# A change to a kernel

A Trainium2 kernel in raw Bass. Each change is traced through the code before it is run; then its result is given, and at the end why.

## The inputs

From the reference program:

~~~python
kernel_name = 'mk_xattn_ffn_d1_seqx_r2_d386d2'
~~~

The reference program's inputs, by name, type and shape:

~~~text
x: float32 [1, 4096, 512]
ctx_2048: float32 [1, 3202, 1024]
mask_BxS2_if0: int32 [1, 3202]
L0_xattn_W_in: float32 [512, 512]
L0_xattn_b_in: float32 [512]
L0_xattn_g_res: float32 [512]
L0_xattn_g_init: float32 [1024]
L0_ffn_w1: float32 [512, 2048]
L0_ffn_b1: float32 [2048]
L0_ffn_w2: float32 [2048, 512]
L0_ffn_b2: float32 [512]
~~~

## The kernel

This version passes the check below. Parts that the changes do not touch are left out, as marked.

~~~python
import math
from contextlib import ExitStack
import concourse.bass as bass
from concourse import mybir
ALU = mybir.AluOpType
ACT = mybir.ActivationFunctionType
F32 = mybir.dt.float32
F32R = mybir.dt.float32r
BF16 = mybir.dt.bfloat16
I32 = mybir.dt.int32
U32 = mybir.dt.uint32
P = 128
S, D, HID = 4096, 512, 2048
CTX, DG = 3202, 1024
TI = 4
GR = P * TI
NG = S // GR
NT = S // P
K = D // P
M = HID // P
XR = 16
SR = 4
R = 4
BLK = P * R
HIST = 16
HP = HIST // R
NB = 7
NA = 2
STEP = BLK - HIST
# ... lines 30 to 32 left out
STORED = 16
MJ = 26
WCH = 8
WC = 2048
# ... lines 37 to 41 left out
B_COEF = math.exp(-0.001)
CREDIT = 2
ONE = 1
def wait_apart(engine, sem, value):
    engine.wait_ge(sem, value)
    engine.nop(nofuse=True)
class Tally:
# ... lines 49 to 54 left out
    def looped(self, i, first, per):
        self.entered, self.per = self.n, per
        self.base = (i - first) * per
# ... lines 58 to 61 left out
def xattn_ffn(nc, x, ctx, mask, w_in, b_in, g_res, g_init, w1, b1, w2, b2, out):
# ... lines 63 to 70 left out
    table = nc.dram_tensor("scan_table", [NB * STEP, D], F32, kind="Internal").ap()
    es = ExitStack()
    with es:
        def sb(name, shape, dt=F32):
            return es.enter_context(nc.sbuf_tensor(name, shape, dt))
# ... lines 76 to 78 left out
        KB = 1024
        SLAB = HEAD + (16 + 8 + 8 + 8 + 2 + 8 + 8 + 8 + 4) * KB
        slab = sb("slab", [P, SLAB // 4])
# ... lines 82 to 94 left out
        xt_hi = place("xt_hi", [P, K, GR], F32R, 8 * KB)
        xt_lo = place("xt_lo", [P, K, GR], F32R, 8 * KB)
        win_hi = place("win_hi", [P, K, D], F32R, offset=w_lo_at + 6 * WC * 4)
        win_lo = place("win_lo", [P, K, D], F32R, offset=w_lo_at + 7 * WC * 4)
# ... lines 99 to 107 left out
        cl = place("cl", [P, R, D], F32, 8 * KB)
# ... lines 109 to 112 left out
        oh_p = place("oh_p", [P, MJ, P], BF16, offset=w_hi_at + 5 * WC * 4)
        win_raw = place("win_raw", [P, K, D], F32, offset=w_hi_at + 4 * WC * 4)
        early_at = [x_next_at]
        def early(name, shape, dt=F32):
            t = place(name, shape, dt, offset=early_at[0])
            n = 2 if dt == BF16 else 4
            for v in shape[1:]:
                n *= v
            early_at[0] += -(-n // 32) * 32
            assert early_at[0] <= x_next_at + 8 * KB
            return t
        oh_q = early("oh_q", [P, MJ, NT], BF16)
        ch_all = place("ch_all", [P, R, D], F32, offset=x_cur_at)
        cl_next = place("cl_next", [P, R, D], F32, offset=w_lo_at + 5 * WC * 4)
        ch_next = place("ch_next", [P, R, D], F32, offset=w_hi_at)
        def xa(t):
            return (xa_odd if t // 8 % 2 else xa_even)[:, t % 8, :]
        b_in_b = sb("b_in_b", [P, D])
        b2_b = sb("b2_b", [P, D])
        g_init_b = sb("g_init_b", [P, D])
        ident = sb("ident", [P, P])
        tri = early("tri", [P, P])
# ... lines 135 to 141 stand in the diff
        st_a = sb("st_a", [P, 2, 6])
        mv_a = sb("mv_a", [P, XR, 2])
        va_a = sb("va_a", [P, 2])
        ra = sb("ra", [P, XR])
        mr_a = sb("mr_a", [P, 2])
        na_bias = sb("na_bias", [P, XR])
        st_b = sb("st_b", [P, TI, 6])
        mv_b = sb("mv_b", [P, TI, 2])
        va_b = sb("va_b", [P, TI])
        rb = sb("rb", [P, TI])
        ss_h = sb("ss_h", [P, R])
        ss_l = sb("ss_l", [P, R])
        ss_h_next = sb("ss_h_next", [P, R])
# ... lines 155 to 160 stand in the diff
        cum_f = early("cum_f", [P, 3, MJ])
        one_row = early("one_row", [P, MJ])
        cum_i = early("cum_i", [P, 3, MJ], I32)
        ia = early("ia", [P, MJ], I32)
        ib = early("ib", [P, MJ], I32)
# ... lines 166 to 173 stand in the diff
        plug_f = early("plug_f", [P, NG, TI])
        plug = sb("plug", [P, NT], I32)
        idx = sb("idx", [P, TI], I32)
        def bank(name):
            return es.enter_context(nc.psum_tensor(name, [P, 512], F32))
        t_bank = [bank(f"t_bank{i}") for i in range(2)]
        h_bank = [bank(f"h_bank{i}") for i in range(2)]
        acc = [bank(f"acc{i}") for i in range(TI)]
        first_bank = [t_bank[0], t_bank[1], acc[2]]
        p_bank = [acc[0], acc[1], h_bank[1]]
# ... lines 184 to 188 left out
        x1_stored = [sem(f"x1_stored{i}") for i in range(SR)]
# ... lines 190 to 196 left out
        table_stored = sem("table_stored")
# ... lines 198 to 204 left out
        onehots = sem("onehots")
# ... lines 206 to 229 left out
        rc_ready = sem("rc_ready")
        scaled = sem("scaled")
# ... lines 232 to 248 left out
        def _(sp):
            sp.dma_start(xa(0), x_v[0, :, 0, :]).then_inc(xa_loaded[0], 16)
            for i in range(2):
                c = slice(i * D // 2, (i + 1) * D // 2)
                sp.dma_start(win_raw[:, :, c], win_v[:, :, c]).then_inc(win_loaded[i], 16)
            wait_apart(sp, mask_cleared, 1)
            full = CTX // MJ
            sp.dma_start(mask_i[0:full, :], mask_v[0:full * MJ].rearrange("(p j) -> p j", j=MJ)).then_inc(mask_loaded, 16)
            sp.dma_start(mask_i[full:full + 1, 0:CTX - full * MJ],
                         mask_v[full * MJ:CTX].rearrange("(p j) -> p j", p=1)).then_inc(mask_loaded, 16)
            def load_tile(t):
                sp.dma_start(xa(t), x_v[t // TI, :, t % TI, :]).then_inc(xa_loaded[t % XR], 16)
            def load_first_rows(dst, cols, loaded):
                p = ZEROS // R
                n = R - ZEROS % R
                sp.dma_start(dst[p:p + 1, R - n:R, :], ctx_v[0:n, cols].rearrange("(p j) d -> p j d", p=1))\
                    .then_inc(loaded, 16)
                sp.dma_start(dst[p + 1:P, :, :], ctx_v[n:BLK - ZEROS, cols].rearrange("(p j) d -> p j d", j=R))\
                    .then_inc(loaded, 16)
            def block_rows(b):
                return ctx_v[bass.ds(block_start(b), BLK), :].rearrange("(p j) d -> p j d", j=R)
            def load_low_half(b):
                sp.dma_start(cl[:], block_rows(b)[:, :, 0:D]).then_inc(cl_loaded, 16)
            def load_high_half(b, j):
                wait_apart(sp, sq_done, R * b + j - 1)
                sp.dma_start(ch[:, j % 2, :], block_rows(b)[:, j, D:DG]).then_inc(ch_loaded[j % 2], 16)
            def store_block(b, src):
                wait_apart(sp, block_ready, b + 1)
                sp.dma_start(table[bass.ds(STEP * b, STEP), :].rearrange("(p j) d -> p j d", j=R),
                             src[HP:P, :, :]).then_inc(table_stored, 16)
            def load_w1(q):
                c = slice(q * D, (q + 1) * D)
                sp.dma_start(w_raw[:, 0:K, c], w1_v[:, :, c]).then_inc(w1_loaded[q], 16)
            def load_w2(c):
                sp.dma_start(w_raw[:, 4 + c, :].rearrange("p (m n) -> p m n", m=4), w2_v[c, :, :, :])\
                    .then_inc(w2_loaded[c], 16)
            def store_x1(t):
                wait_apart(sp, acc_read, t + 1)
                sp.dma_start(x1_dram[t // TI, :, t % TI, :], xa(t)).then_inc(x1_stored[t % SR], 16)
            def wait_x1(t):
                wait_apart(sp, x1_stored[t % SR], 16 * (t // SR + 1))
            sp.sem_inc(table_stored, STORED)
            for t in range(1, 8):
                load_tile(t)
            wait_apart(sp, zeroed, 2)
            load_first_rows(ch_all, slice(D, DG), ch_all_loaded)
            load_tile(8)
            load_first_rows(cl, slice(0, D), cl_loaded)
            load_tile(9)
            sp.dma_start(ch_next[:], block_rows(1)[:, :, D:DG]).then_inc(ch_next_loaded, 16)
            sp.dma_start(cl_next[:], block_rows(1)[:, :, 0:D]).then_inc(cl_next_loaded, 16)
            for t in range(NT):
                if t > 0:
                    store_x1(t - 1)
                if t + 10 < NT:
# ... lines 304 to 333 stand in the diff
            def group(g, scan, more, prep):
                if scan:
                    b = NA + g
                    load_high_half(b, 2)
                    load_high_half(b, 3)
                if prep:
                    wait_apart(sp, x_cur_ready, g + 1)
                    sp.dma_start(x_next[:], x1_dram[g + 1, :, :, :]).then_inc(x_next_loaded, 16)
                if scan:
                    store_block(b, cl)
                if more:
                    wait_apart(sp, table_stored, STORED + 16 * (NA + g + 1))
                    load_high_half(NA + g + 1, 0)
                    load_high_half(NA + g + 1, 1)
                    load_low_half(NA + g + 1)
                for i in range(TI):
                    wait_apart(sp, acc_read, NT + TI * g + i + 1)
                    sp.dma_start(out_v[g, :, i, :], x_cur[:, i, :]).then_inc(out_stored, 16)
            with sp.Fori(0, NB - NA - 1) as g:
                group(g, True, True, True)
            group(NB - NA - 1, True, False, True)
            with sp.Fori(NB - NA, NG - 1) as g:
                group(g, False, False, True)
            group(NG - 1, False, False, False)
            wait_apart(sp, out_stored, 16 * TI * NG)
            wait_apart(sp, table_stored, STORED + 16 * NB)
        @block.gpsimd
        def _(pool):
            own = Tally(pool_self)
            def step(ins):
                wait_apart(pool, pool_self, own.inc(ins))
# ... lines 365 to 374 left out
            pool.iota(iota_p[:], [[1, P]], base=0, channel_multiplier=0,
                      allow_small_or_imprecise_dtypes=True).then_inc(consts_made, 1)
            pool.memset(neg_half[:], -0.5).then_inc(pool_self, 1)
            own.n += 1
            def band_part(q):
                step(pool.affine_select(out=band[:], in_=band[:], compare_op=ALU.not_equal, fill=A ** (R * q),
                                        base=q + 1, pattern=[[-1, P]], channel_multiplier=1))
            def scales(t0, n):
                u = slice(t0 % XR, t0 % XR + n)
                wait_apart(pool, mv_a_ready, t0 + n)
                step(pool.tensor_scalar(va_a[:, 0:n], mv_a[:, u, 1], 1.0 + RMS_EPS, LN_EPS * RMS_EPS, ALU.mult, ALU.add))
                step(pool.tensor_tensor(ra[:, u], va_a[:, 0:n], neg_half[:, 0:n], ALU.pow))
                step(pool.tensor_tensor(mr_a[:, 0:n], mv_a[:, u, 0], ra[:, u], ALU.mult))
                pool.tensor_scalar(na_bias[:, u], mr_a[:, 0:n], -1.0, 1.0, ALU.mult, ALU.mult).then_inc(ra_ready, n)
            def low_w1(q, k, high_ready):
                pool.wait_ge(w_hi_done, high_ready)
                r = slice(q * D, (q + 1) * D)
                pool.tensor_tensor(w_lo[:, k, r], w_raw[:, k, r], w_hi[:, k, r].bitcast(F32),
                                   ALU.subtract).then_inc(w1_ready, 1)
            def low_w2(c, q, high_ready):
                pool.wait_ge(w_hi_done, high_ready)
# ... lines 396 to 407 stand in the diff
            def gather_indices(g):
                step(pool.tensor_copy(idx[:], plug[:, bass.ds(TI * g, TI)]))
            def add_bias(i):
                step(pool.tensor_tensor(x_next[:, i, :], x_next[:, i, :], b_in_b[:], ALU.add))
            def add_context(g, i, blocks):
                rows = table[0:STEP * blocks, :]
                pool.indirect_dma_start(x_next[:, i, :], None, rows, bass.IndirectOffsetOnAxis(
                    ap=idx[:, i:i + 1].bitcast(U32), axis=0), compute_op=ALU.add).then_inc(gathered[i], 16)
            def group_scale(g):
                wait_apart(pool, mv_b_ready, TI * (g + 1))
                step(pool.tensor_scalar(va_b[:], mv_b[:, :, 1], LN_EPS, 1.0, ALU.add, ALU.mult))
# ... lines 419 to 479 stand in the diff
                if prep:
                    gather_indices(g + 1)
                    pool.wait_ge(x_next_loaded, 16 * (g + 2))
                    for i in range(TI):
                        add_bias(i)
                if first:
                    for q in range(4):
                        low_w2(2, q, 6)
                if prep:
                    blocks = NA + g + 1 if scan else NB
                    wait_apart(pool, table_stored, STORED + 16 * blocks)
                    for i in range(TI):
                        add_context(g + 1, i, blocks)
                    group_scale(g + 1)
            for g in range(NB - NA):
                group(g, True, True)
            with pool.Fori(NB - NA, NG - 1) as g:
                own.looped(g, NB - NA, 1 + TI + 1)
                group(g, False, True)
            own.left(NG - 1 - (NB - NA))
            group(NG - 1, False, False)
        @block.scalar
        def _(act):
# ... lines 503 to 506 left out
            def load_w1(q):
                c = slice(q * D, (q + 1) * D)
                act.dma_start(w_raw[:, 0:K, c], w1_v[:, :, c]).then_inc(w1_loaded[q], 16)
# ... lines 510 to 512 left out
            def high_w1(q):
                c = slice(q * D, (q + 1) * D)
                act.wait_ge(w1_loaded[q], 16)
                act.activation(w_hi[:, 0:K, c], w_raw[:, 0:K, c], ACT.Copy).then_inc(w_hi_done, 1)
            def high_w2(c):
                act.wait_ge(w2_loaded[c], 16)
                act.activation(w_hi[:, 4 + c, :], w_raw[:, 4 + c, :], ACT.Copy).then_inc(w_hi_done, 1)
# ... lines 520 to 522 left out
            def tile_norm(t):
# ... lines 524 to 527 left out
                act.activation(n_rows[:, t % TI, :], xa(t), ACT.Identity, bias=na_bias[:, u:u + 1],
                               scale=ra[:, u:u + 1]).then_inc(n_ready, 1)
            def tile_high(t):
                act.wait_ge(t_done, t + 1)
                if t >= HB:
                    act.wait_ge(h_used, t - HB + 1)
                act.activation(h_hi[:, t % HB, :], first_bank[t % 3][:], ACT.Copy).then_inc(t_hi, 1)
            def squares(j, high, rows, sum_h, sum_l):
# ... lines 536 to 547 stand in the diff
                               ACT.Copy).then_inc(t_hi, 1)
            tile_norm(0)
            act.wait_ge(g_res_loaded, 16)
            for k in range(K):
                act.wait_ge(win_t, k + 1)
                act.activation(win_hi[:, k, :], acc[k][:], ACT.Copy, scale=g_res_c[:, k:k + 1]).then_inc(win_hi_done, 1)
            tile_high(0)
            tile_norm(1)
            for v, src in ((g_init_b, g_init[0:D]), (b_in_b, b_in), (b2_b, b2)):
                act.dma_start(v[:], src.rearrange("(a n) -> a n", a=1).to_broadcast([P, D])).then_inc(small_loaded, 16)
            act.dma_start(b1_c[:], b1.rearrange("(m p) -> p m", p=P),
                          allow_slow_non_contiguous=True).then_inc(small_loaded, 16)
            tile_high(1)
            tile_norm(2)
            for t in range(NT):
                if t + 2 < NT:
# ... lines 564 to 575 stand in the diff
                        act.wait_ge(cl_loaded, 32)
                    squares(t - 5, ch_all[:, t - 5, :], cl, ss_h, ss_l)
                if 9 <= t <= 12:
                    if t == 9:
# ... lines 580 to 597 stand in the diff
                    transposed_high(0, 0)
                    transposed_high(0, 1)
                if t == 31:
                    transposed_high(0, 2)
                    transposed_high(0, 3)
            act.wait_ge(small_loaded, 16 * 4)
            def group(g, scan, prep):
                first = isinstance(g, int) and g == 0
                for m in range(M):
                    act.wait_ge(ffn1_done, M * g + m + 1)
                    if prep and m == M - 1:
                        transposed_high(g + 1, 0)
                        transposed_high(g + 1, 1)
                    act.wait_ge(h_used, NT + M * g + m - HB + 1)
# ... lines 612 to 626 stand in the diff
                        if m == 7:
                            for j in range(SR):
                                act.wait_ge(x1_stored[j], 16 * NT // SR)
                            high_w2(2)
                        if m == 8:
                            high_w1(3)
                        if m == 10:
                            high_w2(3)
# ... lines 635 to 638 left out
            with act.Fori(1, NB - NA) as g:
                own.looped(g, 1, R)
                group(g, True, True)
            own.left(NB - NA - 1)
            with act.Fori(NB - NA, NG - 1) as g:
# ... lines 644 to 646 left out
        def _(pe):
            pe.wait_ge(consts_made, 4)
            for k in range(K):
                pe.wait_ge(win_loaded[k // 2], 16)
                for c in range(K):
                    ins = nc.tensor.transpose(acc[k][:, c * P:(c + 1) * P], win_raw[:, c, k * P:(k + 1) * P], ident[:])
                ins.then_inc(win_t, 1)
            def transpose_first(t):
                pe.wait_ge(n_ready, t + 1)
                if t >= 3:
                    pe.wait_ge(t_lo, t - 2)
                elif t == 2:
                    pe.wait_ge(win_lo_done, K)
                for k in range(K):
                    ins = nc.tensor.transpose(first_bank[t % 3][:, k * P:(k + 1) * P],
                                              n_rows[:, t % TI, k * P:(k + 1) * P], ident[:])
                ins.then_inc(t_done, 1)
            def split_product(dst, a_hi, a_lo, b_hi, b_lo, first, final):
                nc.tensor.matmul(dst, a_hi, b_hi, start=first, stop=False)
                nc.tensor.matmul(dst, a_hi, b_lo, start=False, stop=False)
                return nc.tensor.matmul(dst, a_lo, b_hi, start=False, stop=final)
            def project(t):
                pe.wait_ge(t_lo, t + 1)
                if t >= 3:
                    pe.wait_ge(acc_read, t - 2)
                for k in range(K):
                    c = slice(k * P, (k + 1) * P)
                    if t == 0:
                        pe.wait_ge(win_hi_done, k + 1)
                        pe.wait_ge(win_lo_done, k + 1)
                    ins = split_product(p_bank[t % 3][:], h_hi[:, t % HB, c], h_lo[:, t % HB, c],
                                        win_hi[:, k, :], win_lo[:, k, :], k == 0, k == K - 1)
                ins.then_inc(h_used, 1)
            def carry(b, rows, dst):
                pe.wait_ge(l3_ready, b + 1)
                nc.tensor.matmul(dst, band[:], rows[:, R - 1, :], start=True, stop=True).then_inc(carried, 1)
# ... lines 683 to 685 left out
            def count_positions():
                pe.wait_ge(onehots, 3)
                for j in range(MJ):
                    ins = nc.tensor.matmul(h_bank[0][:, 0:NT], oh_p[:, j, :], oh_q[:, j, :], start=(j == 0), stop=(j == MJ - 1))
                ins.then_inc(counted, 1)
            def count_before():
                pe.wait_ge(cnt_ready, 1)
                nc.tensor.matmul(h_bank[0][:, 64:64 + NG], tri[:], row_tot[:], start=True, stop=True)
                nc.tensor.matmul(h_bank[0][:, 96:96 + NG], ones[:], row_tot[:], start=True, stop=True).then_inc(cnt_summed, 1)
            def transpose_second(g, i):
                pe.wait_ge(n_b_ready, TI * g + i + 1)
                pe.wait_ge(t_lo, NT + TI * g + i - 1)
                for k in range(K):
                    ins = nc.tensor.transpose(t_bank[i % 2][:, k * P:(k + 1) * P], n_rows[:, i, k * P:(k + 1) * P], ident[:])
# ... lines 700 to 708 stand in the diff
                    mask_totals()
# ... lines 710 to 720 stand in the diff
                    transpose_second(0, 1)
                if t == 31:
                    transpose_second(0, 2)
                    transpose_second(0, 3)
                project(t)
            pe.wait_ge(acc_read, NT - 2)
            pe.wait_ge(block_ready, NA)
            def ffn1(g, m):
# ... lines 729 to 734 left out
                if m == 0:
                    pe.wait_ge(t_hi, NT + TI * (g + 1))
                    pe.wait_ge(t_lo, NT + TI * (g + 1))
                for k in range(K):
                    c = slice(m * P, (m + 1) * P)
                    ins = split_product(h_bank[m % 2][:], w_hi[:, k, c], w_lo[:, k, c], xt_hi[:, k, :], xt_lo[:, k, :],
                                        k == 0, k == K - 1)
                ins.then_inc(ffn1_done, 1)
            def ffn2(g, m):
                pe.wait_ge(h_split, ONE + M * g + m + 1)
                if m == 0:
                    pe.wait_ge(acc_read, NT + TI * g)
# ... lines 747 to 751 left out
                for i in range(TI):
                    s = slice(i * P, (i + 1) * P)
                    ins = split_product(acc[i][:], h_hi[:, m % HB, s], h_lo[:, m % HB, s], w_hi[:, c, r], w_lo[:, c, r],
# ... lines 755 to 758 left out
            def group(g, scan, prep):
                for m in range(M):
# ... lines 761 to 766 left out
                    if scan and m == 6:
                        carry(NA + g, cl, t_bank[0][:])
# ... lines 769 to 773 left out
            with pe.Fori(0, NB - NA) as g:
                group(g, True, True)
            with pe.Fori(NB - NA, NG - 1) as g:
# ... lines 777 to 779 left out
        def _(dve):
            own = Tally(dve_self)
            def step(ins):
                dve.wait_ge(dve_self, own.inc(ins))
            dve.memset(mask_i[:], 0).then_inc(mask_cleared, 1)
            step(dve.memset(one_row[:], 1.0))
            dve.sem_inc(h_split, ONE)
            def tile_stats(t):
                dve.wait_ge(xa_loaded[t % XR], 16 * (t // XR) + 16)
                wait_apart(dve, dve_self, own.inc(dve.bn_stats(st_a[:, t % 2, :], xa(t))))
                dve.bn_aggr(mv_a[:, t % XR, :], st_a[:, t % 2, :]).then_inc(mv_a_ready, 1)
# ... lines 791 to 797 left out
            def scan_row(b, rows, j):
                if j == 1:
                    dve.wait_ge(scaled, R * b + R)
                ins = dve.scalar_tensor_tensor(rows[:, j, :], rows[:, j - 1, :], A, rows[:, j, :], ALU.mult, ALU.add)
                if j == R - 1:
                    ins.then_inc(l3_ready, 1)
                else:
                    step(ins)
            def add_carry(b, carry, rows, js):
                if 0 in js:
                    dve.wait_ge(carried, b + 1)
                for j in js:
                    ins = dve.scalar_tensor_tensor(rows[:, j, :], carry, A ** (j + 1), rows[:, j, :], ALU.mult, ALU.add)
                if R - 1 in js:
                    ins.then_inc(block_ready, 1)
            def bits(out_, in_, a, op0, b=None, op1=None):
                if op1 is None:
                    step(dve.tensor_scalar(out_, in_, a, None, op0))
                else:
                    step(dve.tensor_scalar(out_, in_, a, b, op0, op1))
            def mask_parts():
# ... lines 819 to 822 left out
                step(dve.tensor_copy(part_f[:], part_i[:]))
                for v in range(3):
                    step(dve.tensor_tensor_scan(cum_f[:, v, :], one_row[:], part_f[:, v, :], 0.0, ALU.mult, ALU.add))
                dve.tensor_copy(part_f[:, :, 0], cum_f[:, :, MJ - 1]).then_inc(tot_ready, 1)
            def mask_positions():
                dve.wait_ge(tot_summed, 1)
                step(dve.tensor_tensor(cum_f[:], cum_f[:], h_bank[0][:, 64:67].unsqueeze(2).to_broadcast([P, 3, MJ]), ALU.add))
                step(dve.tensor_copy(cum_i[:], cum_f[:]))
            def mask_carries():
                bits(ia[:], cum_i[:, 0, :], 11, ALU.logical_shift_right)
                step(dve.tensor_tensor(ib[:], cum_f[:, 1, :], ia[:], ALU.add))
                bits(ia[:], ib[:], 11, ALU.logical_shift_right)
                step(dve.tensor_tensor(ic[:], cum_f[:, 2, :], ia[:], ALU.add))
                bits(cum_i[:, 2, :], ic[:], 22, ALU.logical_shift_left)
                bits(cum_i[:, 1, :], ib[:], LOW, ALU.bitwise_and, 11, ALU.logical_shift_left)
                bits(cum_i[:, 0, :], cum_i[:, 0, :], LOW, ALU.bitwise_and)
                step(dve.tensor_tensor(ia[:], cum_i[:, 0, :], cum_i[:, 1, :], ALU.bitwise_or))
                step(dve.tensor_tensor(ia[:], ia[:], cum_i[:, 2, :], ALU.bitwise_or))
            def mask_places():
                step(dve.tensor_copy(fa[:], ia[:]))
                step(dve.tensor_scalar(fa[:], fa[:], -1.0, None, ALU.add))
                step(dve.tensor_scalar(fb[:], fa[:], 0.0, float(S), ALU.is_lt, ALU.mult))
# ... lines 845 to 851 stand in the diff
                bits(ic[:], ia[:], TI - 1, ALU.bitwise_and)
                step(dve.tensor_tensor(ib[:], ib[:], ic[:], ALU.bitwise_or))
                step(dve.tensor_copy(pos_q[:], ib[:]))
# ... lines 855 to 864 stand in the diff
                    dve.wait_ge(win_hi_done, k + 1)
                    dve.scalar_tensor_tensor(win_lo[:, k, :], acc[k][:], g_res_c[:, k:k + 1], win_hi[:, k, :].bitcast(F32),
                                             ALU.mult, ALU.subtract).then_inc(win_lo_done, 1)
            def count_rows():
                dve.wait_ge(counted, 1)
                step(dve.tensor_scalar(cnt[:].rearrange("p g i -> p (g i)"), h_bank[0][:, 0:NT], 1.0, None, ALU.min))
                for i in range(1, TI):
                    step(dve.tensor_tensor(cnt[:, :, i], cnt[:, :, i], cnt[:, :, i - 1], ALU.add))
                dve.tensor_copy(row_tot[:], cnt[:, :, TI - 1]).then_inc(cnt_ready, 1)
            def finish_plug():
                dve.wait_ge(cnt_summed, 1)
                step(dve.tensor_copy(grp[:], h_bank[0][:, 96:96 + NG]))
                step(dve.tensor_tensor_scan(fa[:, 0:NG], one_row[:, 0:NG], grp[:], -1.0, ALU.mult, ALU.add))
                step(dve.tensor_tensor(fa[:, 0:NG], fa[:, 0:NG], grp[:], ALU.subtract))
                step(dve.tensor_tensor(fa[:, 0:NG], fa[:, 0:NG], h_bank[0][:, 64:64 + NG], ALU.add))
                step(dve.tensor_tensor(plug_f[:], cnt[:], fa[:, 0:NG].unsqueeze(2).to_broadcast([P, NG, TI]), ALU.add))
                dve.tensor_scalar(plug[:], plug_f[:].rearrange("p g i -> p (g i)"), 0.0, float(OFF), ALU.max, ALU.add).then_inc(plug_ready, 1)
# ... lines 882 to 886 left out
            def second_norm(g, i):
                dve.wait_ge(mv_b_ready, TI * (g + 1))
                dve.wait_ge(rb_ready, g + 1)
                if isinstance(g, int) and g == 0:
                    dve.wait_ge(t_done, NT - TI + i + 1)
                else:
                    dve.wait_ge(t_done, NT + TI * g)
                dve.tensor_scalar(n_rows[:, i, :], x_next[:, i, :], mv_b[:, i, 0:1], rb[:, i:i + 1],
                                  ALU.subtract, ALU.mult).then_inc(n_b_ready, 1)
            def transposed_low(g, i):
                dve.wait_ge(t_hi, NT + TI * g + i + 1)
                dve.tensor_tensor(xt_lo[:, :, i * P:(i + 1) * P], t_bank[i % 2][:].rearrange("p (k r) -> p k r", k=K),
                                  xt_hi[:, :, i * P:(i + 1) * P].bitcast(F32), ALU.subtract).then_inc(t_lo, 1)
# ... lines 900 to 908 stand in the diff
            tile_stats(5)
            for t in range(NT):
                if t > 0:
# ... lines 912 to 918 stand in the diff
                if t == 5:
                    mask_carries()
                if t == 6:
                    mask_places()
                if t == 7:
                    mask_rows()
                if t == 8:
                    one_hots_q()
                if t == 9:
# ... lines 928 to 953 stand in the diff
                if t == 29:
                    for i in range(TI):
                        second_norm(0, i)
                if t == 30:
                    transposed_low(0, 0)
                    transposed_low(0, 1)
                if t == 31:
                    transposed_low(0, 2)
                    transposed_low(0, 3)
            tile_add(NT - 1)
            def group(g, scan, prep):
                first = isinstance(g, int) and g == 0
                for m in range(M):
# ... lines 967 to 970 left out
                    dve.wait_ge(h_used, NT + M * g + m - HB + 1)
                    dve.tensor_tensor(h_lo[:, m % HB, :], g_f32[:], h_hi[:, m % HB, :].bitcast(F32),
                                      ALU.subtract).then_inc(h_split, 1)
                    if scan and m == 5:
                        for j in range(1, R):
                            scan_row(NA + g, cl, j)
                    if scan and m == 7:
                        add_carry(NA + g, t_bank[0][:], cl, range(R))
                    if first and m == 10:
                        dve.wait_ge(w_hi_done, 7)
                        for k in range(K):
# ... lines 982 to 984 left out
                    if first and m == 11:
# ... lines 986 to 1000 left out
                for i in range(TI):
                    if i < TI - 1:
                        dve.wait_ge(acc_done, (TI - 1) * g + i + 1)
                    else:
                        dve.wait_ge(h_used, NT + M * (g + 1))
                    dve.tensor_tensor(x_cur[:, i, :], acc[i][:], x_cur[:, i, :], ALU.add).then_inc(acc_read, 1)
            group(0, True, True)
            with dve.Fori(1, NB - NA) as g:
                own.looped(g, 1, R - 2 + TI)
                group(g, True, True)
            own.left(NB - NA - 1)
            with dve.Fori(NB - NA, NG - 1) as g:
                own.looped(g, NB - NA, TI)
                group(g, False, True)
            own.left(NG - 1 - (NB - NA))
# ... lines 1016 to 1019 left out
def kernel(**inputs):
# ... lines 1021 to 1030 left out
    for i, (shape, dtype) in enumerate(_OUTS):
        dt = _mybir.dt.from_np(_np.dtype(dtype))
        args.append(nc.dram_tensor(f"out_{i}_dram", shape, dt, kind="ExternalOutput").ap())
# ... lines 1034 to 1036 left out
~~~

## The check

Each version is built for the chip and then run in the instruction-level simulator with its race detector on. The run must end, and the outputs must be finite and agree with the reference within bounds. A version can fail by a data race, a semaphore race, a deadlock, NaN or inf, wrong values, a read of memory that it has not written, or a refusal by the build. The simulator fills memory that was never written with NaN and refuses most reads of bytes that still belong to an earlier tile.

## Change 1, to the kernel above

~~~diff
--- before.py
+++ after.py
@@ -135,7 +135,6 @@
         ones = early("ones", [P, P])
         band = sb("band", [P, P])
         iota_p = early("iota_p", [P, P])
-        iota_b = early("iota_b", [P, P], BF16)
         b1_c = sb("b1_c", [P, M])
         g_res_c = sb("g_res_c", [P, K])
         neg_half = sb("neg_half", [P, TI])
@@ -155,6 +154,7 @@
         ss_l_next = sb("ss_l_next", [P, R])
         ss = sb("ss", [P, R])
         rc = sb("rc", [P, R])
+        rc_next = sb("rc_next", [P, R])
         mask_i = early("mask_i", [P, MJ], I32)
         part_i = early("part_i", [P, 3, MJ], I32)
         part_f = early("part_f", [P, 3, MJ])
@@ -166,8 +166,8 @@
         ic = early("ic", [P, MJ], I32)
         fa = early("fa", [P, MJ])
         fb = early("fb", [P, MJ])
-        pos_p = early("pos_p", [P, MJ], BF16)
-        pos_q = early("pos_q", [P, MJ], BF16)
+        pos_p = early("pos_p", [P, MJ])
+        pos_q = early("pos_q", [P, MJ])
         cnt = early("cnt", [P, NG, TI])
         row_tot = early("row_tot", [P, NG])
         grp = early("grp", [P, NG])
@@ -304,30 +304,30 @@
                     if t + 10 >= XR:
                         wait_x1(t + 10 - XR)
                     load_tile(t + 10)
-                if t == 16:
-                    store_block(0, cl)
-                if t == 18:
+                if t == 17:
                     wait_apart(sp, plug_ready, 1)
                     for j in range(TI):
                         wait_x1(j)
                     sp.dma_start(x_next[:], x1_dram[0, :, :, :]).then_inc(x_next_loaded, 16)
-                if t == 20:
+                if t == 18:
+                    store_block(0, cl)
+                if t == 22:
                     wait_apart(sp, table_stored, STORED + 16)
+                    store_block(1, cl_next)
+                if t == 23:
                     load_low_half(NA)
-                if t == 21:
-                    store_block(1, cl_next)
-                if t == 22:
+                if t == 24:
                     load_high_half(NA, 0)
                     load_high_half(NA, 1)
                 if t == 26:
+                    load_w1(1)
+                if t == 29:
                     wait_apart(sp, table_stored, STORED + 16 * 2)
                     load_w2(1)
-                if t == 28:
-                    load_w1(2)
-                if t == 30:
-                    load_w1(3)
             store_x1(NT - 1)
+            load_w1(2)
             load_w2(2)
+            load_w1(3)
             load_w2(3)
             for t in range(NT - SR, NT):
                 wait_x1(t)
@@ -396,12 +396,12 @@
                 r = slice(q * D, (q + 1) * D)
                 pool.tensor_tensor(w_lo[:, 4 + c, r], w_raw[:, 4 + c, r], w_hi[:, 4 + c, r].bitcast(F32),
                                    ALU.subtract).then_inc(w2_ready, 1)
-            def context_scale(b, sum_h, sum_l):
+            def context_scale(b, sum_h, sum_l, out_):
                 pool.wait_ge(sq_done, R * b + R)
                 step(pool.tensor_tensor(ss[:], sum_h[:], sum_l[:], ALU.add))
                 step(pool.tensor_scalar(ss[:], ss[:], 1.0 / DG, RMS_EPS, ALU.mult, ALU.add))
-                step(pool.tensor_tensor(rc[:], ss[:], neg_half[:], ALU.pow))
-                pool.tensor_scalar(rc[:], rc[:], B_COEF, 1.0, ALU.mult, ALU.mult).then_inc(rc_ready, 1)
+                step(pool.tensor_tensor(ss[:], ss[:], neg_half[:], ALU.pow))
+                pool.tensor_scalar(out_[:], ss[:], B_COEF, 1.0, ALU.mult, ALU.mult).then_inc(rc_ready, 1)
             def times_g_init(b, j, rows):
                 pool.wait_ge(sq_done, R * b + j + 1)
                 pool.tensor_tensor(rows[:, j, :], rows[:, j, :], g_init_b[:], ALU.mult).then_inc(g_scaled, 1)
@@ -419,61 +419,57 @@
                 pool.tensor_tensor(rb[:], va_b[:], neg_half[:], ALU.pow).then_inc(rb_ready, 1)
             pool.memset(cl[:], 0.0).then_inc(zeroed, 1)
             pool.memset(ch_all[:], 0.0).then_inc(zeroed, 1)
-            scales(0, 1)
-            scales(1, 1)
-            scales(2, 2)
+            for t in range(4):
+                scales(t, 1)
             for q in range(HP):
                 band_part(q)
             pool.sem_inc(consts_made, 1)
             scales(4, 2)
             for t in range(NT):
-                if t % 2 == 0 and t + 6 < NT:
-                    scales(t + 6, 2)
                 if t == 5:
                     pool.wait_ge(small_loaded, 16 * 4)
                 if 5 <= t <= 8:
                     times_g_init(0, t - 5, cl)
                 if t == 8:
-                    context_scale(0, ss_h, ss_l)
+                    context_scale(0, ss_h, ss_l, rc)
                 if 9 <= t <= 12:
                     times_g_init(1, t - 9, cl_next)
                 if t == 12:
-                    context_scale(1, ss_h_next, ss_l_next)
-                if t in (13, 14):
-                    for k in (0, 1):
-                        low_w1(0, 2 * (t - 13) + k, 1)
-                if t in (16, 17):
-                    for q in (0, 1):
-                        low_w2(0, 2 * (t - 16) + q, 2)
-                if t == 19:
+                    context_scale(1, ss_h_next, ss_l_next, rc_next)
+                if t == 18:
                     pool.wait_ge(plug_ready, 1)
                     gather_indices(0)
                     pool.wait_ge(x_next_loaded, 16)
-                if t in (20, 21):
-                    add_bias(2 * (t - 20))
-                    add_bias(2 * (t - 20) + 1)
-                if t == 23:
-                    wait_apart(pool, table_stored, STORED + 16 * 2)
-                    for i in range(TI):
-                        add_context(0, i, 2)
-                if t in (26, 27):
-                    for k in (0, 1):
-                        low_w1(1, 2 * (t - 26) + k, 3)
+                if t in (19, 20):
+                    add_bias(2 * (t - 19))
+                    add_bias(2 * (t - 19) + 1)
+                if t % 2 == 0 and t + 6 < NT:
+                    scales(t + 6, 2)
+            wait_apart(pool, table_stored, STORED + 16 * 2)
+            for i in range(TI):
+                add_context(0, i, 2)
+            for k in range(K):
+                low_w1(0, k, 1)
             group_scale(0)
             for q in range(4):
-                low_w2(1, q, 4)
+                low_w2(0, q, 2)
             def group(g, scan, prep):
+                first = isinstance(g, int) and g == 0
+                if first:
+                    for k in range(K):
+                        low_w1(1, k, 3)
+                    for q in range(4):
+                        low_w2(1, q, 4)
                 if scan:
                     for j in range(R):
                         times_g_init(NA + g, j, cl)
-                    context_scale(NA + g, ss_h, ss_l)
+                    context_scale(NA + g, ss_h, ss_l, rc)
                 pool.wait_ge(n_b_ready, TI * (g + 1))
                 if not isinstance(g, int) or g > 0:
                     pool.wait_ge(out_stored, 16 * TI * g)
                 for i in range(TI):
                     ins = pool.tensor_tensor(x_cur[:, i, :], x_next[:, i, :], b2_b[:], ALU.add)
                 ins.then_inc(x_cur_ready, 1)
-                first = isinstance(g, int) and g == 0
                 if first:
                     for k in range(K):
                         low_w1(2, k, 5)
@@ -536,12 +532,12 @@
                 v = own.inc(act.activation(high, high, ACT.Square, accum_out=sum_h[:, j:j + 1]))
                 act.wait_ge(act_self, v)
                 act.activation(high, rows[:, j, :], ACT.Square, accum_out=sum_l[:, j:j + 1]).then_inc(sq_done, 1)
-            def scale_rows(b, rows, js):
+            def scale_rows(b, rows, by, js):
                 if 0 in js:
                     act.wait_ge(rc_ready, b + 1)
                 for j in js:
                     act.wait_ge(g_scaled, R * b + j + 1)
-                    act.activation(rows[:, j, :], rows[:, j, :], ACT.Copy, scale=rc[:, j:j + 1]).then_inc(scaled, 1)
+                    act.activation(rows[:, j, :], rows[:, j, :], ACT.Copy, scale=by[:, j:j + 1]).then_inc(scaled, 1)
             def transposed_high(g, i):
                 act.wait_ge(t_done, NT + TI * g + i + 1)
                 act.activation(xt_hi[:, :, i * P:(i + 1) * P], t_bank[i % 2][:].rearrange("p (k r) -> p k r", k=K),
@@ -564,12 +560,10 @@
                     tile_high(t + 2)
                 if t + 3 < NT:
                     tile_norm(t + 3)
-                if t == 8:
+                if t == 16:
                     load_w1(0)
-                if t == 11:
+                if t == 19:
                     load_w2(0)
-                if t == 15:
-                    load_w1(1)
                 if 5 <= t <= 8:
                     if t == 5:
                         act.wait_ge(ch_all_loaded, 32)
@@ -580,18 +574,14 @@
                         act.wait_ge(ch_next_loaded, 16)
                         act.wait_ge(cl_next_loaded, 16)
                     squares(t - 9, ch_next[:, t - 9, :], cl_next, ss_h_next, ss_l_next)
-                if t in (10, 11):
-                    scale_rows(0, cl, (2 * (t - 10), 2 * (t - 10) + 1))
-                if t == 13:
+                if t in (11, 12):
+                    scale_rows(0, cl, rc, (2 * (t - 11), 2 * (t - 11) + 1))
+                if t in (15, 16):
+                    scale_rows(1, cl_next, rc_next, (2 * (t - 15), 2 * (t - 15) + 1))
+                if t == 23:
                     high_w1(0)
-                if t in (14, 15):
-                    scale_rows(1, cl_next, (2 * (t - 14), 2 * (t - 14) + 1))
-                if t == 16:
+                if t == 26:
                     high_w2(0)
-                if t == 20:
-                    high_w1(1)
-                if t == 29:
-                    high_w2(1)
                 if t == 30:
                     for j in range(SR):
                         act.wait_ge(x1_stored[j], 16 * 24 // SR)
@@ -612,15 +602,19 @@
                     act.activation(h_hi[:, m % HB, :], h_bank[m % 2][:], ACT.Gelu, bias=b1_c[:, m:m + 1])
                     act.wait_ge(h_split, ONE + M * g + m)
                     act.activation(g_f32[:], h_bank[m % 2][:], ACT.Gelu, bias=b1_c[:, m:m + 1]).then_inc(gelu_done, 1)
-                    if scan and m <= 2:
+                    if first and m == 0:
+                        high_w1(1)
+                    if first and m == 1:
+                        high_w2(1)
+                    if scan and first <= m <= 2 + first:
                         b = NA + g
-                        for j in ((0, 1), (2,), (3,))[m]:
+                        for j in ((0, 1), (2,), (3,))[m - first]:
                             act.wait_ge(ch_loaded[j % 2], 16 * (2 * g + j // 2 + 1))
                             if j == 0:
                                 act.wait_ge(cl_loaded, 16 * (b + 1))
                             squares(j, ch[:, j % 2, :], cl, ss_h, ss_l)
                     if scan and m == 4:
-                        scale_rows(NA + g, cl, range(R))
+                        scale_rows(NA + g, cl, rc, range(R))
                     if first:
                         if m == 5:
                             high_w1(2)
@@ -700,9 +694,10 @@
                 ins.then_inc(t_done, 1)
             transpose_first(0)
             transpose_first(1)
-            project(0)
-            transpose_first(2)
-            for t in range(1, NT):
+            for t in range(3):
+                project(t)
+                transpose_first(t + 2)
+            for t in range(3, NT):
                 if t + 2 < NT:
                     transpose_first(t + 2)
                 if t == 3:
@@ -710,11 +705,11 @@
                 if t == 12:
                     count_positions()
                 if t == 14:
+                    count_before()
+                if t == 15:
                     pe.wait_ge(consts_made, 5)
                     carry(0, cl, acc[3][:])
-                if t == 15:
-                    count_before()
-                if t == 18:
+                if t == 20:
                     carry(1, cl_next, acc[3][:])
                 if t == 30:
                     transpose_second(0, 0)
@@ -845,7 +840,6 @@
                 step(dve.tensor_tensor(fa[:], fa[:], fb[:], ALU.add))
                 step(dve.tensor_scalar(ia[:], fa[:], -1.0, float(S), ALU.max, ALU.min))
             def mask_rows():
-                step(dve.tensor_copy(iota_b[:], iota_p[:]))
                 bits(ib[:], ia[:], 2, ALU.arith_shift_right, P - 1, ALU.bitwise_and)
                 step(dve.tensor_copy(pos_p[:], ib[:]))
                 bits(ib[:], ia[:], 9, ALU.arith_shift_right, 2, ALU.logical_shift_left)
@@ -855,10 +849,10 @@
             def one_hots_p(j0, j1):
                 n = j1 - j0
                 dve.tensor_tensor(oh_p[:, j0:j1, :], pos_p[:, j0:j1].unsqueeze(2).to_broadcast([P, n, P]),
-                                  iota_b[:].unsqueeze(1).to_broadcast([P, n, P]), ALU.is_equal).then_inc(onehots, 1)
+                                  iota_p[:].unsqueeze(1).to_broadcast([P, n, P]), ALU.is_equal).then_inc(onehots, 1)
             def one_hots_q():
                 dve.tensor_tensor(oh_q[:], pos_q[:].unsqueeze(2).to_broadcast([P, MJ, NT]),
-                                  iota_b[:, 0:NT].unsqueeze(1).to_broadcast([P, MJ, NT]), ALU.is_equal).then_inc(onehots, 1)
+                                  iota_p[:, 0:NT].unsqueeze(1).to_broadcast([P, MJ, NT]), ALU.is_equal).then_inc(onehots, 1)
             def low_w_in(ks):
                 dve.wait_ge(g_res_loaded, 16)
                 for k in ks:
@@ -900,9 +894,9 @@
             tile_stats(0)
             tile_stats(1)
             low_w_in((0, 1))
+            tile_stats(2)
             tile_low(0)
             low_w_in((2, 3))
-            tile_stats(2)
             tile_stats(3)
             tile_low(1)
             tile_stats(4)
@@ -912,7 +906,7 @@
                     tile_add(t - 1)
                 if t + 2 < NT:
                     tile_low(t + 2)
-                if t == 1:
+                if t == 2:
                     mask_parts()
                 if t == 4:
                     mask_positions()
@@ -928,26 +922,32 @@
                     one_hots_p(0, MJ // 2)
                 if t == 10:
                     one_hots_p(MJ // 2, MJ)
-                if t == 12:
+                if t == 13:
                     scan_row(0, cl, 1)
                     scan_row(0, cl, 2)
-                if t == 13:
+                    count_rows()
+                if t == 14:
                     scan_row(0, cl, 3)
-                    count_rows()
                 if t == 15:
-                    add_carry(0, acc[3][:], cl, range(R))
+                    finish_plug()
                 if t == 16:
+                    add_carry(0, acc[3][:], cl, (0, 1))
+                if t == 17:
+                    add_carry(0, acc[3][:], cl, (2, 3))
+                if t == 18:
                     scan_row(1, cl_next, 1)
                     scan_row(1, cl_next, 2)
-                    finish_plug()
-                if t == 17:
+                if t == 19:
                     scan_row(1, cl_next, 3)
-                if t == 19:
-                    add_carry(1, acc[3][:], cl_next, (0, 1))
-                if t == 20:
-                    add_carry(1, acc[3][:], cl_next, (2, 3))
-                if t + 6 < NT:
+                if t == 21:
+                    add_carry(1, acc[3][:], cl_next, range(R))
+                if t < 23:
                     tile_stats(t + 6)
+                if t == 23:
+                    tile_stats(29)
+                    tile_stats(30)
+                if t == 24:
+                    tile_stats(31)
                 if t == 28:
                     for i in range(TI):
                         second_stats(0, i)
~~~

### Trace

1. Hunks in order.
 - `iota_b` goes; `rc_next` (16 B) is new; `pos_p`/`pos_q` become F32.
 - SP: `x_next` load at t=17, `store_block(0)` at 18, `store_block(1)` at 22, block 2 loads at 23/24, weight loads later.
 - Pool: `context_scale` gains `out_`; scales move to the end of trips; `add_context`, `low_w1(0)` and `low_w2(0)` follow the loop; `low_w1(1)`/`low_w2(1)` enter group 0.
 - ACT: `scale_rows` gains `by`; splits and squares shift.
 - PE: project/transpose order, `count_before`, both carries.
 - DVE: one-hots read `iota_p`; scan, carry and stats are rescheduled.

2. Early area. `iota_b` took 256 B. Each position table goes from 52 B (64 padded) to 104 B (128 padded), +128 B for both. The area shrinks by 128 B, so its 8 KB assert holds. `rc_next` adds 16 B outside; the total depends on omitted lines and the growth is tiny.

3. One-hots. Does DVE read `iota_p` before Pool's iota finishes? PE starts with `wait_ge(consts_made, 4)`, and the first read is at DVE t=8, after `tile_add(7)` needed PE's products. The F32 compare writes BF16 in SBUF, which is legal on VectorE. The sentinel 4096 gives q=32, outside 0..31, and -1 gives q=-4. The values are unchanged.

4. PE start. New order: T0 T1 P0 T2 P1 T3 P2 T4, then T5 P3.
 - P0 writes `acc[0]` after `win_lo_done` 1 and ends only after 4, so P1 into `acc[1]` and T2 into `acc[2]` come after every low split.
 - P1 needs `t_lo` 2: DVE does stats2, low0, splits 2 and 3, stats3, low1 before its loop. ACT reaches `tile_high(1)` before `tile_norm(2)`; nothing there needs T2.
 - P2 needs `t_lo` 3 from DVE t=0, fed by T2, already issued. T4 then serves ACT t=2.
 - Trip 3 is still in `range(3, NT)`, so `mask_totals` runs; DVE `mask_parts` at t=2 needs only P1.
 No cycle in the start-up.

5. Scales. `scales(t, 1)` for t=0..3 waits `mv_a_ready` 1..4. In the loop, t=8 does `context_scale(0)` (`sq_done` 4, ACT t=8) and then `scales(14, 2)`. ACT t=8 normalises tile 11, covered by `scales(10, 2)` of Pool t=4, so ACT gets there. Pool t=6 releases tiles 12 and 13, enough for ACT through t=10; `scales(14, 2)` serves ACT t=11. Pool t=12 needs `sq_done` 8 from ACT t=12, whose tile 15 was released at Pool t=8. Pool t=18 blocks for `x_next_loaded` 16, which needs SP t=17 (`plug_ready`, DVE t=15); tiles to 23 are already released, so ACT can reach t=20. The last, t=24, waits `mv_a_ready` 32, given by `tile_stats(31)` at DVE t=24, whose load was at SP t=21. Every wait has an independent source.

6. Stats. Is `st_a` overwritten too early by 29 and 30 in one trip? 29 uses slot 1 and 30 slot 0; the last reader of slot 0 is 28's aggregation, followed by 29's bn_stats with a wait. Through t=22 tiles reach 28, then 29, 30 and 31: all 32 once. `mv_a` slots 13..15 were read for tiles that `tile_add(22)` already implies normalised.

7. Context scale. `ss` is read by the final op and rewritten at the next block. Between blocks 0 and 1, Pool's `scales(14, 2)` has self-waits on later Pool instructions. `rc` is rewritten for block 2 only after `sq_done` 12, raised by ACT after its block 0 scaling. `rc_next` is written at Pool t=12 and read after `rc_ready` 2.

8. Scan and carries.
 - `scaled` 4 comes at ACT t=12, DVE t=13 scans and runs `count_rows` (PE's count at t=12), and PE t=14 runs `count_before` after `cnt_ready`.
 - DVE t=14 raises `l3_ready` 1; PE t=15 carries into `acc[3]`; DVE adds rows 0,1 at 16 and 2,3 at 17.
 - Could carry(1) overwrite `acc[3]` while rows 2,3 are read? PE t=20 waits `l3_ready` 2 from DVE t=19, later in DVE order than 17. `add_carry(1)` is at t=21.
 `h_bank[0]` readers and writers alternate through `cnt_ready` and `cnt_summed`; its groups do not stay open across another start.

9. SP. `x_next` covers the early area; `plug_ready` follows the last reader of `plug_f`, and PE's `tri` and `ones` reads precede `cnt_summed`. `store_block(0)` at 18 follows DVE t=17. `table_stored` is 16, then 32; SP waits 32 before issuing store 1, so no mixed increments can satisfy it. `store_block(1)` needs DVE t=21, already reached since `store_x1(21)` implies DVE t=22. `cl` is reloaded at t=23, after the wait for 32. `load_w2(1)` waits 48, which also covers `cl_next` if `w_raw` shares `w_lo`; that placement line is left out. Loads into chunks 6 and 7 still follow `store_x1(NT - 1)`.

10. Tail of the loop. `add_context` waits 48, adds after waited biases, and DVE t=28 reads by `gathered`. `group_scale(0)` follows `low_w1(0)`, needing `w_hi_done` 1 from ACT t=23. DVE t=29 needs `rb_ready` and `t_done` 32; PE's T31 comes before P29 and needs only `t_lo` 30 from DVE t=27. This closes.

11. Group 0. `w_hi_done` order: w1(0)=1, w2(0)=2, w1(1)=3 at m=0, w2(1)=4 at m=1, w1(2)=5, w2(2)=6, w1(3)=7, w2(3)=8, matching 1,2,3,4,5,6,7. FFN m=0 uses only the first quarter, so ACT reaches m=0 and 1; Pool then serves quarter 1 before m=4. Squares run at m=1,2,3 with indices 0,1,2; in later groups `first` is False and they are m=0,1,2. SP's j=2,3 loads wait `sq_done` 9 and 10 from m=1. Scaling at m=4 awaits Pool's third `rc_ready`, which needs only `w_hi_done` 4 and the squares. `high_w2(1)` overwrites `oh_p` long after `counted`; `low_w2(1)` overwrites `cl_next` after the 48 wait. The PE weight waits are in omitted lines, but increments keep their order and totals.

12. Forecast: no fault found. The riskiest new access is the second carry into `acc[3]` against the split `add_carry(0)`; `pe.wait_ge(l3_ready, b + 1)` closes it. The remaining doubt lies in omitted waits and placements.

Verdict before the run: it passes the check (chance of passing: 86 in 100).

### Result

The version failed with a semaphore race.

~~~text
SemaphoreRace: Activation (I-1555) waits for semaphore $122 x1_stored1 >= 96, which can be met by SP (I-253) (incremented it to 96) and also by SP (I-277) (incremented it to 112): on hardware the wait may pass after either.
~~~

## Trying a fix

At ACT t=30 `act.wait_ge(x1_stored[j], 16 * 24 // SR)` needs 96. For `x1_stored1`, tiles 1, 5, ..., 21 make 96 (SP I-253); tile 25 makes 112 (I-277). Store 25 waits for `acc_read` 26, not for store 21, so neither the wait nor the counted increments precede it. Before the change, `high_w2(1)` at t=29 first awaited a load that SP issued after store 25; that likely made the wait redundant, as the Trainium skill's DMA page has semaphore writes land after earlier writes of their engine. Moving `high_w2(1)` into group 0 removed this cover. A repair must order stores 24 to 27 after stores 20 to 23. Holding them on SP mends all four semaphores and leaves the split in group 0. The later waits for 128 count every store.

~~~diff
--- before.py
+++ after.py
@@ -300,4 +300,6 @@
             for t in range(NT):
                 if t > 0:
+                    if 24 <= t - 1 < 24 + SR:
+                        wait_x1(t - 1 - SR)
                     store_x1(t - 1)
                 if t + 10 < NT:
~~~

SP waits for 96 on each semaphore before issuing the store that makes 112, so that increment follows all increments ACT counts; the new wait is itself followed by the 112. It depends only on a store issued four trips earlier, so it closes no cycle and takes no space. The remaining risk is another ordering that the early `high_w2(1)` supplied, or a fault in group 0 that the stopped run never reached. Chance of passing: 84 in 100.

The patched version passed the check.

The pass confirms that holding the stores of tiles 24 to 27 closes the race and that nothing it hid in group 0 fails the check; the patched version was not run on a chip. It is a cure: each increment to 112 now follows a wait for 96. Each of these stores now waits for the store four tiles before it; store 24 may still overlap stores 21 to 23. The "must" of the try is too strict: stores ordered after the ACT wait, or counts known to be complete before it, would be safe as well. Which earlier DMA protected the old wait remains an inference. The earlier `wait_x1` calls are unchanged.

## Why change 1 failed

The deciding rule concerns a wait for at least a count. An increment that it did not count is safe when ordered after the wait or after the increments it counted. `store_x1` waits only for `acc_read`, and the last `wait_x1` inside the loop is for tile 15, so neither order held.

`x1_stored[0]` likely escapes the message because `load_tile(31)` follows `store_x1(20)`, and `tile_stats(31)` waits for that load before tile 24 is added.

A chip is exposed too. The Trainium skill's DMA page says two DMAs in flight on one semaphore can fill each other's count, and that completion is not FIFO per issuing engine. What an early pass would damage rests on placement lines that are left out, and no run shows it.

The trace in hindsight. No step visited `act.wait_ge(x1_stored[j], 16 * 24 // SR)`. Step 9 ruled out mixed increments for `table_stored` alone, and step 10 passed over ACT t=30. Step 5's "Every wait has an independent source" asks whether a wait is met, which cannot show which increments meet it.

The diff prints both moves: `high_w2(1)` leaves t=29, and `load_w2(1)` goes from t=26 to t=29. The printed `store_x1` and `wait_x1` show that no `wait_x1` separates stores that share a semaphore late in the loop.

Step 3 has a slip: for -1 the value is -4, then OR with 3 gives -1. It still lies outside 0..31, so the conclusion stands. Step 10 has another: `transpose_first(31)` waits for `t_lo` 29, which `tile_low(28)` gives at DVE t=26, and for `n_ready` 32, not for `t_lo` 30 from t=27. Its conclusion also stands. Step 4 says that `mask_parts` at t=2 needs only P1, but `tile_low(4)` stands before it in that DVE trip and follows T4, which PE issues after P2. PE issues T4 before trip 3, so no cycle arises there.

A similar place is SP t=6, where `wait_x1(0)` follows the issue of `store_x1(4)`. The message does not name it. There `load_tile(11)`, issued after `store_x1(0)`, is awaited by `tile_stats(11)` at DVE t=5, which likely covers it. The patched version leaves that place to this indirect cover.

To carry over. When a change moves a DMA load or its wait, list the unchanged waits, on any engine, that count DMAs sharing a semaphore. For each, check that every increment it does not count is ordered after the wait or after the increments it counts, or that the count was already known to be complete before the wait.
